# A change to a kernel

A Trainium2 kernel in Tile. Each change is traced through the code before it is run; then its result is given, and at the end why.

## The inputs

The reference program's inputs, by name, type and shape:

~~~text
x: float32 [4, 256, 256]
ctx_2048: float32 [4, 64, 256]
itok_BxS_0_1023: int32 [4, 256]
L0_xattn_ln_w: float32 [256]
L0_xattn_ln_b: float32 [256]
L0_xattn_wq: float32 [2048, 256]
L0_xattn_wq_scale: float32 []
L0_xattn_q_in_scale: float32 [256]
L0_xattn_wqx: float32 [2048, 256]
L0_xattn_wqx_scale: float32 []
L0_xattn_qx_in_scale: float32 [256]
L0_xattn_wk: float32 [1024, 256]
L0_xattn_wk_scale: float32 []
L0_xattn_k_in_scale: float32 [256]
L0_xattn_wv: float32 [1024, 256]
L0_xattn_wv_scale: float32 []
L0_xattn_v_in_scale: float32 [256]
L0_xattn_w_kv_x: float32 [2048, 256]
L0_xattn_qln_w: float32 [128]
L0_xattn_qln_b: float32 [128]
L0_xattn_kln_w: float32 [128]
L0_xattn_kln_b: float32 [128]
L0_xattn_qxln_w: float32 [128]
L0_xattn_qxln_b: float32 [128]
L0_xattn_kxln_w: float32 [128]
L0_xattn_kxln_b: float32 [128]
L0_xattn_wproj: float32 [256, 4096]
L0_xattn_proj_w_scale: float32 []
L0_xattn_proj_in_scale: float32 []
L0_xattn_proj_smooth: float32 [4096]
L0_ffn_gate_weight: float32 [32, 256]
L0_ffn_gate_up_proj: float32 [32, 192, 256]
L0_ffn_down_proj: float32 [32, 256, 96]
L0_ffn_similarity: float32 [32, 32]
L1_xattn_W_kvc: float32 [256, 64]
L1_xattn_W_dq: float32 [256, 96]
L1_xattn_W_uq: float32 [96, 2048]
L1_xattn_W_qr: float32 [96, 1024]
L1_xattn_W_uk: float32 [64, 2048]
L1_xattn_W_kr: float32 [64, 64]
L1_xattn_W_uv: float32 [64, 2048]
L1_xattn_W_o: float32 [2048, 256]
L1_ffn_wq_gate: int32 [704, 256]
L1_ffn_s_gate: float32 [704]
L1_ffn_wq_up: int32 [704, 256]
L1_ffn_s_up: float32 [704]
L1_ffn_wq_down: int32 [256, 704]
L1_ffn_s_down: float32 [256]
~~~

## The kernel

This version passes the check below. Parts that the changes do not touch are left out, as marked.

~~~python
import math
from contextlib import ExitStack
import concourse.bass as bass
from concourse import mybir
from concourse.masks import make_identity
F32 = mybir.dt.float32
F32R = mybir.dt.float32r
BF16 = mybir.dt.bfloat16
U16 = mybir.dt.uint16
U32 = mybir.dt.uint32
I32 = mybir.dt.int32
AF = mybir.ActivationFunctionType
# ... lines 13 to 15 left out
P = 128
B, S, H = 4, 256, 256
SC = 64
NT = B * S // P
KC = H // P
EPS = 1e-5
NH, D = 16, 128
# ... lines 23 to 27 left out
KVC, QC, R = 64, 96, 64
# ... lines 29 to 32 left out
COLS = {}
_at = 0
for _name, _n in (
    ("ln_w", 2), ("ln_b", 2), ("in_scale", 8),
    ("qln_w", 1), ("qln_b", 1), ("kln_w", 1), ("kln_b", 1),
    ("qxln_w", 1), ("qxln_b", 1), ("kxln_w", 1), ("kxln_b", 1),
    ("smooth", 32), ("s_gate", HC), ("s_up", HC),
    ("ws", 4), ("proj_in", 1), ("proj_w", 1),
):
    COLS[_name] = (_at, _n)
    _at += _n
NCOL = _at
def build(tc, ctx, t, out):
    nc = tc.nc
    const = ctx.enter_context(tc.tile_pool(name="const", bufs=1))
    small = ctx.enter_context(tc.tile_pool(name="small", bufs=3))
    ln = ctx.enter_context(tc.tile_pool(name="ln", bufs=2))
    psum = ctx.enter_context(tc.tile_pool(name="psum", bufs=8, space=PSUM))
    def bank(name):
        return psum.tile([P, 512], F32, tag="bank", name=name)
    xs = const.tile([P, NT, H], F32, name="xs")
    for n in range(NT):
        nc.sync.dma_start(xs[:, n, :], t["x"][n * P : (n + 1) * P, :])
    cols = const.tile([P, NCOL], F32, name="cols")
    nc.sync.dma_start(cols[:], t["cols"])
    ctxT = const.tile([P, KC, B * SC], F32, name="ctxT")
    nc.sync.dma_start(ctxT[:], t["ctxT"].rearrange("(k p) n -> p k n", p=P))
    def col(name, i=0, rows=P):
        at = COLS[name][0] + i
        return cols[:rows, at : at + 1]
    ident = const.tile([P, P], F32, name="ident")
    make_identity(nc, ident[:])
    mhalf = const.tile([P, 16], F32, name="mhalf")
    nc.gpsimd.memset(mhalf[:], -0.5)
# ... lines 67 to 71 left out
        nc.sync.dma_start(simb[j * NE : (j + 1) * NE, j * NE : (j + 1) * NE], t["sim"])
    def rstd_of(dst, var, name):
        n = var.shape[-1]
        ve = small.tile([P, n], F32, tag="ve", name=f"ve_{name}")
        nc.vector.tensor_scalar(ve[:], var, EPS, None, ALU.add)
        nc.gpsimd.tensor_tensor(dst, ve[:], mhalf[:, :n], ALU.pow)
    def layer_norm(dst, src, name):
        st = small.tile([P, 6], F32, tag="ln_st", name=f"ln_st_{name}")
        nc.vector.bn_stats(st[:], src)
        mv = small.tile([P, 2], F32, tag="ln_mv", name=f"ln_mv_{name}")
        nc.vector.bn_aggr(mv[:], st[:])
        rs = small.tile([P, 1], F32, tag="ln_rs", name=f"ln_rs_{name}")
        rstd_of(rs[:], mv[:, 1:2], name)
        nc.vector.tensor_scalar(dst, src, mv[:, 0:1], rs[:], ALU.subtract, ALU.mult)
    def transposed_rows(dst, name):
        for m in range(NT // 2):
            ps = bank(f"ps_{name}_{m}")
            psv = ps[:].rearrange("p (n k s) -> p n k s", n=2, k=KC)
            for i in range(2):
                n = 2 * m + i
                xn = ln.tile([P, H], F32, tag="xn", name=f"xn_{name}_{n}")
                layer_norm(xn[:], xs[:, n, :], f"{name}_{n}")
                for k in range(KC):
                    nc.tensor.transpose(psv[:, i, k, :], xn[:, k * P : (k + 1) * P], ident[:])
            dv = dst[:, :, 2 * m * P : (2 * m + 2) * P].rearrange("p k (n s) -> p n k s", n=2)
            for i in range(2):
                if i == 0:
                    nc.vector.tensor_copy(dv[:, i], psv[:, i])
                else:
                    nc.scalar.copy(dv[:, i], psv[:, i])
    def fp8_round(pool, dst, yb, shape, name):
        nc.vector.tensor_scalar(yb, yb, FP8_MAX, -FP8_MAX, ALU.min, ALU.max)
        cb = pool.tile([P, *shape], BF16, tag="fp8_c", bufs=2, name=f"fp8_c_{name}")
        nc.vector.tensor_scalar(cb[:].bitcast(U16), yb.bitcast(U16), 0x7F80, None, ALU.bitwise_and)
        nc.vector.tensor_scalar(cb[:], cb[:], 2.0**-6, 1.5 * 2.0**4, ALU.max, ALU.mult)
        nc.vector.tensor_tensor(yb, yb, cb[:], ALU.add)
        nc.gpsimd.tensor_tensor(dst, yb, cb[:], ALU.subtract)
    def softmax_rows(dst, src, scale, name):
        mx = small.tile([P, 8], F32, tag="sr_mx", name=f"sr_mx_{name}")
        nc.vector.tensor_reduce(mx[:], src, AX.X, ALU.max)
        nc.vector.tensor_tensor(dst, src, mx[:].unsqueeze(2).to_broadcast([P, 8, SC]), ALU.subtract)
        nc.scalar.activation(dst, dst, AF.Exp, scale=scale)
        sm = small.tile([P, 8], F32, tag="sr_sm", name=f"sr_sm_{name}")
        nc.vector.tensor_reduce(sm[:], dst, AX.X, ALU.add)
        nc.vector.reciprocal(sm[:], sm[:])
        nc.gpsimd.tensor_tensor(dst, dst, sm[:].unsqueeze(2).to_broadcast([P, 8, SC]), ALU.mult)
    with ExitStack() as l0:
        one = l0.enter_context(tc.tile_pool(name="l0one", bufs=1))
        wraw = l0.enter_context(tc.tile_pool(name="l0raw", bufs=2))
        wpool = l0.enter_context(tc.tile_pool(name="l0w", bufs=1))
        unit = l0.enter_context(tc.tile_pool(name="l0unit", bufs=2))
        stage = l0.enter_context(tc.tile_pool(name="l0stage", bufs=3))
        quant = l0.enter_context(tc.tile_pool(name="l0quant", bufs=2))
        prob = l0.enter_context(tc.tile_pool(name="l0prob", bufs=2))
# ... lines 126 to 131 stand in the diff
            cols[:, COLS["in_scale"][0] : COLS["in_scale"][0] + 8].rearrange("p (j k) -> p j k", k=KC),
            cols[:, COLS["ws"][0] : COLS["ws"][0] + 4].unsqueeze(2).to_broadcast([P, 4, KC]),
            ALU.mult,
        )
        r_sm = one.tile([P, 32], F32, name="r_sm")
        nc.vector.reciprocal(r_sm[:], cols[:, COLS["smooth"][0] : COLS["smooth"][0] + 32])
        pscale = one.tile([P, 1], F32, name="pscale")
        nc.vector.tensor_tensor(pscale[:], col("proj_in"), col("proj_w"), ALU.mult)
        qaff = one.tile([P, 4], F32, name="qaff")
        for i, name in enumerate(("qln_w", "qln_b", "qxln_w", "qxln_b")):
            nc.vector.tensor_scalar(qaff[:, i : i + 1], col(name), isd, None, ALU.mult)
        def halves(dst, src, j, name):
            for k in range(src.shape[1]):
                if j is None:
                    nc.scalar.copy(dst[:, k, 0, :], src[:, k, :])
                    nc.gpsimd.tensor_tensor(dst[:, k, 1, :], src[:, k, :], dst[:, k, 0, :].bitcast(F32), ALU.subtract)
                else:
                    nc.scalar.mul(dst[:, k, 0, :], src[:, k, :], sw[:, j, k : k + 1])
                    nc.vector.scalar_tensor_tensor(
# ... lines 151 to 161 stand in the diff
                at = (j * NH + 4 * c) * D
                nc.sync.dma_start(w[:], t["wproj"][at : at + 4 * D, :].rearrange("(h p) n -> p h n", p=P))
# ... lines 164 to 170 stand in the diff
        def output_weights(c):
            w = wpool.tile([P, 8, 2, H], F32R, tag="wp", name=f"wp2_{c}")
            for j in range(2):
# ... lines 174 to 224 stand in the diff
                cut = slice(h * D, (h + 1) * D)
                nc.scalar.activation(
                    qn[:, cut], src[:, cut], AF.Identity,
# ... lines 228 to 274 stand in the diff
                c, b = self.c, self.b
                name = f"{c}_{b}_{i}"
# ... lines 277 to 283 stand in the diff
                            nc.tensor.matmul(
                                dst, xq[:, j, k, tok], wt[:, k, m, :],
# ... lines 286 to 303 stand in the diff
                ps = []
                for i in range(2):
                    name = f"{self.name}_{g}_{i}"
                    sc = bank(f"ps_s_{name}")
                    for h in range(2):
                        nc.tensor.matmul(
                            sc[:, h * S : (h + 1) * S], self.qT[:, 2 * g + h, i * P : (i + 1) * P], self.kT[:, g, :],
                            start=True, stop=True,
                        )
                    nc.vector.tensor_reduce(
                        mx[:, 2 * i : 2 * i + 2], sc[:].rearrange("p (h s) -> p h s", h=2), AX.X, ALU.max, negate=True
                    )
                    p = prob.tile([P, 2, S], F32, tag="p", bufs=5, name=f"p_{name}")
                    ps.append(p)
                    for h in range(2):
                        at = slice(2 * i + h, 2 * i + h + 1)
                        nc.scalar.activation(
                            p[:, h, :], sc[:, h * S : (h + 1) * S], AF.Exp, bias=mx[:, at], accum_out=sm[:, at]
                        )
                rc = small.tile([P, 4], F32, tag="rc", name=f"rc_{self.name}_{g}")
                nc.vector.reciprocal(rc[:], sm[:])
                for i in range(2):
                    for h in range(2):
                        at = slice(2 * i + h, 2 * i + h + 1)
                        nc.gpsimd.tensor_scalar(ps[i][:, h, :], ps[i][:, h, :], rc[:, at], 1.0, ALU.mult, ALU.mult)
                self.ps[g] = ps
            def weighted(self, g):
                c, b, name = self.c, self.b, f"{self.name}_{g}"
                if self.cats[0] is None:
                    self.cats[0] = quant.tile([P, 4, S], BF16, tag="fp8_y", bufs=3, name=f"cat_{c}_{b}_0")
                ps = self.ps.pop(g)
                pT = prob.tile([P, 2, 2, S], F32, tag="pT", bufs=2, name=f"pT_{name}")
                for i in range(2):
                    pt = bank(f"ps_pt_{name}_{i}")
                    for m in range(2):
                        for h in range(2):
                            at = (2 * m + h) * P
                            nc.tensor.transpose(pt[:, at : at + P], ps[i][:, h, m * P : (m + 1) * P], ident[:])
                    nc.scalar.copy(
                        pT[:, :, :, i * P : (i + 1) * P], pt[:].rearrange("p (m h s) -> p m h s", m=2, h=2)
                    )
                self.pT = pT
            def gather(self, g):
                c, b = self.c, self.b
                o = bank(f"ps_o_{self.name}_{g}")
                for m in range(2):
                    nc.tensor.matmul(
                        o[:], self.v[:, m, g * D : (g + 1) * D], self.pT[:, m].rearrange("p h s -> p (h s)"),
                        start=(m == 0), stop=(m == 1),
                    )
                for h in range(2):
# ... lines 355 to 361 stand in the diff
                for i in range(2):
# ... lines 363 to 369 stand in the diff
            def cross_transpose(self):
                pt = bank(f"ps_xt_{self.name}")
                ptv = pt[:].rearrange("p (g s) -> p g s", g=2)
                for i in range(2):
                    for g in range(2):
                        at = 4 * i + 2 * g
                        nc.tensor.transpose(
                            ptv[:, g, i * P : (i + 1) * P], self.px[:, at : at + 2, :].rearrange("p h s -> p (h s)"), ident[:]
# ... lines 378 to 384 stand in the diff
                for g in range(2):
# ... lines 386 to 392 stand in the diff
                    for h in range(2):
                        hh = 2 * g + h
# ... lines 395 to 461 stand in the diff
    NK = B * SC
    def load(pool, name, shape, dtype=F32):
        a = pool.tile(shape, dtype, name=f"w_{name}")
        src = t[name]
        if len(shape) == 3:
            src = src.rearrange("(k p) n -> p k n", p=P)
        nc.sync.dma_start(a[:], src)
        return a
    mk = keep.tile([QC, B, NH, SC], F32, name="mk")
    vo = keep.tile([P, B, NP, H], F32, name="vo")
    krblk = keep.tile([P, B, 2, SC], F32, name="krblk")
    bad = keep.tile([P, NT, SC], F32, name="bad")
    with ExitStack() as l0:
        one = l0.enter_context(tc.tile_pool(name="moe1", bufs=1))
        work = l0.enter_context(tc.tile_pool(name="moe", bufs=3))
        wts = l0.enter_context(tc.tile_pool(name="moew", bufs=3))
        early = l0.enter_context(ExitStack())
        set1 = early.enter_context(tc.tile_pool(name="l1set", bufs=1))
        set2 = early.enter_context(tc.tile_pool(name="l1setw", bufs=2))
        w_kvc, w_uk = load(set1, "W_kvc2", [P, KC, 2 * KVC]), load(set1, "W_uk", [KVC, NH * D])
        w_uqT = load(set1, "W_uqT", [P, NH, QC])
        w_kr, w_krs = load(set1, "W_kr", [KVC, P]), load(set1, "W_krs", [KVC, P])
        cos, sin = load(keep, "cos", [P, S]), load(keep, "sin", [P, S])
        w_uvT, w_o = load(set1, "W_uvT2", [P, NH, 2 * KVC]), load(set1, "W_o", [P, NH, H])
        sel = one.tile([3 * NE, EC, P], BF16, name="sel")
        nc.sync.dma_start(sel[:], t["sel"].rearrange("e (c p) -> e c p", p=P))
        segi = load(keep, "seg", [P, NT], I32)
        identb = one.tile([P, P], BF16, name="identb")
        nc.vector.tensor_copy(identb[:], ident[:])
        offd = one.tile([P, P], F32, name="offd")
        nc.vector.tensor_scalar(offd[:], ident[:], -1.0, 1.0, ALU.mult, ALU.add)
        nc.vector.tensor_tensor(simb[:], simb[:], offd[:], ALU.mult)
        nc.vector.tensor_tensor(simb[:], simb[:], ident[:], ALU.add)
        iota = one.tile([P, NE], F32, name="iota")
        nc.gpsimd.iota(iota[:], [[1, NE]], base=0, channel_multiplier=0, allow_small_or_imprecise_dtypes=True)
        xT = one.tile([P, KC, B * S], F32, name="moe_xT")
        transposed_rows(xT, "m")
        ps = bank("ps_router")
        lg = ps[:, : NT * NE].rearrange("p (n e) -> p n e", n=NT)
        for n in range(NT):
            for k in range(KC):
                nc.tensor.matmul(
                    lg[:, n, :], xT[:, k, n * P : (n + 1) * P], gateT[:, k, :], start=(k == 0), stop=(k == KC - 1)
                )
        pr = one.tile([P, NT, NE], F32, name="pr")
        m8 = one.tile([P, NT], F32, name="m8")
        nc.vector.tensor_reduce(m8[:], lg, AX.X, ALU.max)
        nc.vector.tensor_tensor(pr[:], lg, m8[:].unsqueeze(2).to_broadcast([P, NT, NE]), ALU.subtract)
        nc.scalar.activation(pr[:], pr[:], AF.Exp)
        nc.vector.tensor_reduce(m8[:], pr[:], AX.X, ALU.add)
        nc.vector.reciprocal(m8[:], m8[:])
        nc.vector.tensor_tensor(pr[:], pr[:], m8[:].unsqueeze(2).to_broadcast([P, NT, NE]), ALU.mult)
        tv = one.tile([P, NT, TOPK], F32, name="tv")
        ti = one.tile([P, NT, TOPK], U32, name="ti")
# ... lines 516 to 518 left out
        tif = one.tile([P, NT * TOPK], F32, name="tif")
        nc.vector.tensor_copy(tif[:], ti[:].rearrange("p n k -> p (n k)"))
        oh = one.tile([P, NT, TOPK, NE], F32, name="oh")
        ohv = oh[:].rearrange("p n k e -> p (n k) e")
        nc.vector.tensor_tensor(
            ohv,
            tif[:].unsqueeze(2).to_broadcast([P, NT * TOPK, NE]),
            iota[:].unsqueeze(1).to_broadcast([P, NT * TOPK, NE]),
            ALU.is_equal,
        )
        wt = one.tile([P, NT, TOPK], F32, name="wt")
        nc.vector.tensor_reduce(m8[:], tv[:], AX.X, ALU.add)
        nc.vector.tensor_scalar(m8[:], m8[:], 1e-12, None, ALU.max)
        nc.vector.reciprocal(m8[:], m8[:])
        nc.vector.tensor_tensor(wt[:], tv[:], m8[:].unsqueeze(2).to_broadcast([P, NT, TOPK]), ALU.mult)
        cand = one.tile([P, NT, NSEL, NSEL], F32, name="cand")
        for m in range(2):
            pt = bank(f"ps_oh_{m}")
# ... lines 537 to 541 left out
            ohT = work.tile([P, 512], F32, tag="ohT", bufs=2, name=f"ohT_{m}")
            nc.scalar.copy(ohT[:], pt[:])
            rows = bank(f"ps_sim_{m}")
            for i in range(4):
                n = 4 * m + i
                cut = slice(i * P, (i + 1) * P)
                nc.tensor.matmul(rows[:, cut], ohT[:, cut], simb[:], start=True, stop=True)
                pd = work.tile([P, NSEL, NSEL, NE], F32, tag="pd", bufs=2, name=f"pd_{n}")
                nc.vector.tensor_tensor(
                    pd[:],
                    rows[:, cut].rearrange("p (j e) -> p j e", j=NSEL).unsqueeze(2).to_broadcast([P, NSEL, NSEL, NE]),
                    oh[:, n, :NSEL, :].unsqueeze(1).to_broadcast([P, NSEL, NSEL, NE]),
                    ALU.mult,
                )
                nc.vector.tensor_reduce(cand[:, n], pd[:], AX.X, ALU.add)
        cv = cand[:].rearrange("p n j i -> p (n j) i")
        NJ = NT * NSEL
        best = one.tile([P, NJ], F32, name="best")
        nc.vector.tensor_reduce(best[:], cv, AX.X, ALU.max)
        eq = one.tile([P, NJ, NSEL], F32, name="eq")
        nc.vector.tensor_tensor(eq[:], cv, best[:].unsqueeze(2).to_broadcast([P, NJ, NSEL]), ALU.is_equal)
        left = one.tile([P, NJ], F32, name="left")
        nc.vector.tensor_scalar(left[:], eq[:, :, 0], -1.0, 1.0, ALU.mult, ALU.add)
        for i in range(1, NSEL):
            nc.vector.tensor_tensor(eq[:, :, i], eq[:, :, i], left[:], ALU.mult)
            if i < NSEL - 1:
                nc.vector.tensor_tensor(left[:], left[:], eq[:, :, i], ALU.subtract)
        wu = one.tile([P, NJ], F32, name="wu")
        wuv = wu[:].rearrange("p (n j) -> p n j", n=NT)
        nc.vector.tensor_scalar(wu[:], best[:], THRESHOLD, None, ALU.is_ge)
        nc.vector.tensor_tensor(wuv, wuv, wt[:, :, NSEL:], ALU.mult)
        nc.vector.tensor_tensor(wt[:, :, NSEL:], wt[:, :, NSEL:], wuv, ALU.subtract)
        nc.vector.tensor_tensor(eq[:], eq[:], wu[:].unsqueeze(2).to_broadcast([P, NJ, NSEL]), ALU.mult)
        gain = one.tile([P, NT, NSEL], F32, name="gain")
        nc.vector.tensor_reduce(gain[:], eq[:].rearrange("p (n j) i -> p n i j", n=NT), AX.X, ALU.add)
        nc.vector.tensor_tensor(wt[:, :, :NSEL], wt[:, :, :NSEL], gain[:], ALU.add)
        nc.vector.tensor_tensor(
            ohv, ohv, wt[:].rearrange("p n k -> p (n k)").unsqueeze(2).to_broadcast([P, NT * TOPK, NE]), ALU.mult
        )
        cw = one.tile([P, NT, NE], F32, name="cw")
        nc.vector.tensor_reduce(cw[:], oh[:].rearrange("p n k e -> p n e k"), AX.X, ALU.add)
        ps = bank("ps_kvc")
        for k in range(KC):
            nc.tensor.matmul(ps[:, :NK], w_kvc[:, k, :], ctxT[:, k, :], start=(k == 0), stop=(k == KC - 1))
        kvT = set1.tile([KVC, NK], F32, name="kvT")
        nc.scalar.copy(kvT[:], ps[:KVC, :NK])
        kvblk = set1.tile([P, B, 2, SC], F32, name="kvblk")
        nc.gpsimd.memset(kvblk[:], 0.0)
        for i in range(2):
            rows = slice(i * KVC, (i + 1) * KVC)
# ... lines 592 to 642 left out
        ps = bank("ps_kr")
# ... lines 644 to 647 left out
        for dst, tab, at in ((kr, cos, 0), (kr2, sin, NK)):
# ... lines 649 to 657 left out
        for i in range(2):
            rows = slice(i * R, (i + 1) * R)
# ... lines 660 to 692 left out
            pt = psum.tile([P, 512], BF16, tag="bank", name=f"ps_cw_{m}")
# ... lines 694 to 725 left out
        for half in range(2):
# ... lines 727 to 737 left out
            for m in range(2):
                xb = xs[:, 4 * half + 2 * m : 4 * half + 2 * m + 2, :].rearrange("p n d -> p (n d)")
                nc.vector.tensor_tensor(xb, ys[m][:], xb, ALU.add)
    late = ctx.enter_context(tc.tile_pool(name="late", bufs=1))
    with ExitStack() as l1:
        one = l1.enter_context(tc.tile_pool(name="l1one", bufs=1))
        work = l1.enter_context(tc.tile_pool(name="l1", bufs=2))
# ... lines 745 to 747 left out
        for half in range(2):
# ... lines 749 to 753 left out
        def rotated(b, hg):
# ... lines 755 to 757 left out
            for wt, tab, dst in ((w_qr, cos, qr), (w_qrs, sin, qr2)):
                ps = bank(f"ps_qr_{b}_{hg}")
                for i in range(2):
                    at = (2 * hg + i) * P
# ... lines 762 to 772 left out
        def scores(b, i, hh, qrs):
            mine = slice(i * P, (i + 1) * P)
            sc = bank(f"ps_ls_{b}_{i}_{hh}")
            nc.tensor.matmul(
                sc[:], qcT[:, (2 * b + i) * P : (2 * b + i + 1) * P],
                mk[:, b, 8 * hh : 8 * hh + 8, :].rearrange("p h s -> p (h s)"), start=True, stop=False,
            )
            for j in range(4):
                nc.tensor.matmul(
                    sc[:, j * P : (j + 1) * P], qrs[2 * hh + j // 2][:, j % 2, mine],
                    krblk[:, b].rearrange("p i s -> p (i s)"), start=False, stop=(j == 3),
                )
            p = work.tile([P, 8, SC], F32, tag="p", bufs=4, name=f"l1p_{b}_{i}_{hh}")
            nc.vector.tensor_tensor(
                p[:], sc[:].rearrange("p (h s) -> p h s", h=8),
                bad[:, 2 * b + i, :].unsqueeze(1).to_broadcast([P, 8, SC]), ALU.add,
            )
            softmax_rows(p[:], p[:], 1.0, f"l1_{b}_{i}_{hh}")
            return p
        def weighted(b, i, ps_):
            y = bank(f"ps_ly_{b}_{i}")
            for hh, p in enumerate(ps_):
                pt = bank(f"ps_lt_{b}_{i}_{hh}")
                for j in range(4):
                    nc.tensor.transpose(
                        pt[:, j * P : (j + 1) * P], p[:, 2 * j : 2 * j + 2, :].rearrange("p h s -> p (h s)"), ident[:]
                    )
                pT = work.tile([P, 4, P], F32, tag="pT", bufs=3, name=f"l1pT_{b}_{i}_{hh}")
                nc.scalar.copy(pT[:].rearrange("p j s -> p (j s)"), pt[:])
                for j in range(4):
                    nc.tensor.matmul(
                        y[:, :H], pT[:, j, :], vo[:, b, 4 * hh + j, :],
                        start=(hh == 0 and j == 0), stop=(hh == 1 and j == 3),
                    )
            n = 2 * b + i
            nc.vector.tensor_tensor(xs[:, n, :], y[:, :H], xs[:, n, :], ALU.add)
        waiting = []
        qrs = [rotated(0, hg) for hg in range(4)]
        for b in range(B):
            for i in range(2):
# ... lines 813 to 815 left out
                if waiting:
                    weighted(*waiting.pop())
                waiting.append((b, i, ps_))
        weighted(*waiting.pop())
    with ExitStack() as l1:
        one = l1.enter_context(tc.tile_pool(name="ffn1", bufs=1))
        work = l1.enter_context(tc.tile_pool(name="ffn", bufs=2))
        def less_zero_point(name, shape):
            qi = late.tile(shape, I32, name=f"i_{name}")
            wf = one.tile(shape, F32, name=f"w_{name}")
            rows = t[name].shape[0]
# ... lines 827 to 841 left out
        for half in range(2):
# ... lines 843 to 857 left out
        for half, hT in enumerate(hidden):
# ... lines 859 to 870 left out
def _layout(inputs):
# ... lines 872 to 900 left out
    half = R // 2
# ... lines 902 to 952 left out
~~~

## The check

Each version is built for the chip and then run in the instruction-level simulator with its race detector on. The run must end, and the outputs must be finite and agree with the reference within bounds. A version can fail by a data race, a semaphore race, a deadlock, NaN or inf, wrong values, a read of memory that it has not written, or a refusal by the build. The simulator fills memory that was never written with NaN and refuses most reads of bytes that still belong to an earlier tile. Tile gives a tile its slot at its first write; tiles of one tag take their slots in the order in which the code first writes them, while other ready work may be reordered; a deadlock over slots is found when the kernel is built. The race detector takes semaphore waits and drains, with what follows from them, as order. Queue order serves between TensorE's matmuls and transposes, except in the row-tile case below; on another engine it does not order a compute instruction's write after an earlier compute instruction's read, whatever the distance. It also counts as data races, when nothing orders them, two engines on one PSUM bank and 32-partition quadrant, reads included; two matmuls from different row tiles of one tiling mode into one bank and quadrant; and two Pool instructions in which different Q7 cores both read or both write the same 16 partitions, the cores being counted from each operand's start partition. A wait on an engine's compute instruction covers its earlier compute instructions. Most reads of SBUF or PSUM bytes last written under another tensor's name are refused, padding included.

## Change 1, to the kernel above

~~~diff
--- before.py
+++ after.py
@@ -126,6 +126,14 @@
         isd = 1.0 / math.sqrt(D)
         r_in = one.tile([P, 8], F32, name="r_in")
         nc.vector.reciprocal(r_in[:], cols[:, COLS["in_scale"][0] : COLS["in_scale"][0] + 8])
+        w_in = one.tile([P, 8], F32, name="w_in")
+        b_in = one.tile([P, 8], F32, name="b_in")
+        for dst, name in ((w_in, "ln_w"), (b_in, "ln_b")):
+            at = COLS[name][0]
+            nc.vector.tensor_tensor(
+                dst[:].rearrange("p (j k) -> p j k", k=KC), r_in[:].rearrange("p (j k) -> p j k", k=KC),
+                cols[:, at : at + KC].unsqueeze(1).to_broadcast([P, 4, KC]), ALU.mult,
+            )
         sw = one.tile([P, 4, KC], F32, name="sw")
         nc.vector.tensor_tensor(
             sw[:],
@@ -151,11 +159,13 @@
                         dst[:, k, 1, :], src[:, k, :], sw[:, j, k : k + 1], dst[:, k, 0, :].bitcast(F32), ALU.mult, ALU.subtract
                     )
         raws = {}
+        def load_raw(c, name, wide):
+            w = wraw.tile([P, KC, wide], F32, tag=f"raw{wide}", bufs=2 if wide == 512 else 4, name=f"{name}_{c}")
+            nc.sync.dma_start(w[:], t[name][:, c * wide : (c + 1) * wide].rearrange("(k p) n -> p k n", p=P))
+            raws[c, name] = w
         def load_weights(c):
-            for name, wide in (("wq", 512), ("wqx", 512), ("wk", 256), ("wv", 256), ("wkx", 256), ("wvx", 256)):
-                w = wraw.tile([P, KC, wide], F32, tag=f"raw{wide}", name=f"{name}_{c}")
-                nc.sync.dma_start(w[:], t[name][:, c * wide : (c + 1) * wide].rearrange("(k p) n -> p k n", p=P))
-                raws[c, name] = w
+            for name, wide in (("wq", 512), ("wk", 256), ("wv", 256), ("wqx", 512)):
+                load_raw(c, name, wide)
         def load_output(c):
             for j in range(2):
                 w = wraw.tile([P, 4, H], F32, tag="raw512", name=f"wp_{c}_{j}")
@@ -164,7 +174,7 @@
                 raws[c, "wp", j] = w
         def weights(c):
             w = {}
-            for j, (name, wide) in enumerate((("wq", 512), ("wqx", 512), ("wk", 256), ("wv", 256))):
+            for j, name, wide in ((0, "wq", 512), (2, "wk", 256), (3, "wv", 256), (1, "wqx", 512)):
                 w[name] = wpool.tile([P, KC, 2, wide], F32R, tag=name, name=f"{name}2_{c}")
                 halves(w[name], raws.pop((c, name)), j, f"{name}_{c}")
             return w
@@ -174,51 +184,52 @@
                 halves(w[:, 4 * j : 4 * j + 4], raws.pop((c, "wp", j)), None, f"wp_{c}_{j}")
             return w
         xq = one.tile([P, 4, KC, B * S], F32R, name="xq")
-        def quantize(b):
+        def normed_twice(dst, src, name):
+            st = small.tile([P, 6], F32, tag="ln_st", name=f"ln_st_{name}")
+            nc.vector.bn_stats(st[:], src)
+            mv = small.tile([P, 2], F32, tag="ln_mv", name=f"ln_mv_{name}")
+            nc.vector.bn_aggr(mv[:], st[:])
+            ve = small.tile([P, 1], F32, tag="ve", name=f"ve_{name}")
+            nc.vector.tensor_scalar(ve[:], mv[:, 1:2], 1.0 + EPS, EPS * EPS, ALU.mult, ALU.add)
+            rs = small.tile([P, 1], F32, tag="ln_rs", name=f"ln_rs_{name}")
+            nc.gpsimd.tensor_tensor(rs[:], ve[:], mhalf[:, :1], ALU.pow)
+            nc.vector.tensor_scalar(dst, src, mv[:, 0:1], rs[:], ALU.subtract, ALU.mult)
+        def rows(b):
             ps = bank(f"ps_ln_{b}")
             psv = ps[:].rearrange("p (k n s) -> p k n s", k=KC, n=2)
             for i in range(2):
                 n = 2 * b + i
                 xn = ln.tile([P, H], F32, tag="xn", name=f"xn_a_{n}")
-                layer_norm(xn[:], xs[:, n, :], f"a_{n}")
-                layer_norm(xn[:], xn[:], f"a2_{n}")
+                normed_twice(xn[:], xs[:, n, :], f"a_{n}")
                 for k in range(KC):
                     nc.tensor.transpose(psv[:, k, i, :], xn[:, k * P : (k + 1) * P], ident[:])
-            lnT = ln.tile([P, KC, S], F32, tag="lnT", name=f"lnT_{b}")
-            for k in range(KC):
-                nc.vector.tensor_scalar(
-                    lnT[:, k, :], ps[:, k * S : (k + 1) * S], col("ln_w", k), col("ln_b", k), ALU.mult, ALU.add
-                )
-            for half in range(2):
-                yb = quant.tile([P, 2, KC, S], BF16, tag="fp8_y", bufs=3, name=f"xy_{b}_{half}")
-                for i in range(2):
-                    for k in range(KC):
-                        j = (2 * half + i) * KC + k
-                        nc.scalar.mul(yb[:, i, k, :], lnT[:, k, :], r_in[:, j : j + 1])
-                fp8_round(
-                    quant,
-                    xq[:, 2 * half : 2 * half + 2, :, b * S : (b + 1) * S],
-                    yb[:],
-                    [2, KC, S],
-                    f"x_{b}_{half}",
-                )
-        def head_norms(st, n, name):
-            sm = small.tile([P, n], F32, tag="hn_sm", name=f"hn_sm_{name}")
-            nc.gpsimd.tensor_tensor(sm[:], st[:, :, 1], st[:, :, 4], ALU.add)
+            return ps
+        def quantize(b, half, ps):
+            yb = quant.tile([P, 2, KC, S], BF16, tag="fp8_y", bufs=3, name=f"xy_{b}_{half}")
+            for i in range(2):
+                for k in range(KC):
+                    j = (2 * half + i) * KC + k
+                    nc.scalar.activation(
+                        yb[:, i, k, :], ps[:, k * S : (k + 1) * S], AF.Identity,
+                        bias=b_in[:, j : j + 1], scale=w_in[:, j : j + 1],
+                    )
+            fp8_round(quant, xq[:, 2 * half : 2 * half + 2, :, b * S : (b + 1) * S], yb[:], [2, KC, S], f"x_{b}_{half}")
+        def head_norms(st, n, cuts, name):
+            ms = small.tile([P, n, 2], F32, tag="hn_ms", name=f"hn_ms_{name}")
+            nc.vector.tensor_tensor(ms[:], st[:, :, 1:3], st[:, :, 4:6], ALU.add)
             df = small.tile([P, n], F32, tag="hn_df", name=f"hn_df_{name}")
-            nc.gpsimd.tensor_tensor(df[:], st[:, :, 1], st[:, :, 4], ALU.subtract)
-            m2 = small.tile([P, n], F32, tag="hn_m2", name=f"hn_m2_{name}")
-            nc.gpsimd.tensor_tensor(m2[:], st[:, :, 2], st[:, :, 5], ALU.add)
-            nc.gpsimd.tensor_tensor(df[:], df[:], df[:], ALU.mult)
+            nc.vector.tensor_tensor(df[:], st[:, :, 1], st[:, :, 4], ALU.subtract)
+            nc.vector.scalar_tensor_tensor(df[:], df[:], D / 4.0, df[:], ALU.mult, ALU.mult)
             var = small.tile([P, n], F32, tag="hn_var", name=f"hn_var_{name}")
-            nc.vector.scalar_tensor_tensor(var[:], df[:], D / 4.0, m2[:], ALU.mult, ALU.add)
+            nc.vector.tensor_tensor(var[:], df[:], ms[:, :, 1], ALU.add)
             nc.vector.tensor_scalar(var[:], var[:], 1.0 / D, EPS, ALU.mult, ALU.add)
             rs = small.tile([P, n], F32, tag="hn_rs", name=f"hn_rs_{name}")
-            nc.gpsimd.tensor_tensor(rs[:], var[:], mhalf[:, :n], ALU.pow)
             nb = small.tile([P, n], F32, tag="hn_nb", name=f"hn_nb_{name}")
-            nc.vector.scalar_tensor_tensor(nb[:], sm[:], -0.5, rs[:], ALU.mult, ALU.mult)
+            for a, z in cuts:
+                nc.gpsimd.tensor_tensor(rs[:, a:z], var[:, a:z], mhalf[:, a:z], ALU.pow)
+                nc.vector.scalar_tensor_tensor(nb[:, a:z], ms[:, a:z, 0], -0.5, rs[:, a:z], ALU.mult, ALU.mult)
             return rs, nb
-        def normed_transpose(dst, src, nh, rs, nb, at, w, b, name):
+        def normed_transpose(dst, src, nh, rs, nb, at, w, b, name, split=None):
             qn = stage.tile([P, 4 * D], F32, tag="qn", name=f"qn_{name}")
             ps = bank(f"ps_t_{name}")
             for h in range(nh):
@@ -228,47 +239,52 @@
                     bias=nb[:, at + h : at + h + 1], scale=rs[:, at + h : at + h + 1],
                 )
                 nc.tensor.transpose(ps[:, cut], qn[:, cut], ident[:])
-            nc.vector.tensor_scalar(
-                dst, ps[:, : nh * D].rearrange("p (h s) -> p h s", h=nh), w, b, ALU.mult, ALU.add
-            )
-        ctx2 = one.tile([P, KC, B, 2, SC], F32, name="ctx2")
+            if split is None:
+                made = ps[:, : nh * D].rearrange("p (h s) -> p h s", h=nh)
+            else:
+                made = ps[:, : nh * D].rearrange("p (m g s) -> p m g s", m=split[0], g=split[1])
+            nc.vector.tensor_scalar(dst, made, w, b, ALU.mult, ALU.add)
+        ctx2 = prob.tile([P, KC, B, 2, SC], F32, tag="pT", bufs=2, name="ctx2")
         for i in range(2):
             nc.gpsimd.tensor_copy(ctx2[:, :, :, i, :], ctxT[:].rearrange("p k (b s) -> p k b s", b=B))
+        kxs = one.tile([P, 4, 2, B * SC], F32, name="kxs")
+        vxs = one.tile([P, 4, B, 256], F32, name="vxs")
         def context(c):
             wkx, wvx = raws.pop((c, "wkx")), raws.pop((c, "wvx"))
-            kxT = unit.tile([P, 2, B * SC], F32, tag="kxT", name=f"kxT_{c}")
+            ps = bank(f"ps_kx_{c}")
             for m in range(2):
-                ps = bank(f"ps_kx_{c}_{m}")
                 for k in range(KC):
                     nc.tensor.matmul(
-                        ps[:, :256], ctxT[:, k, m * P : (m + 1) * P], wkx[:, k, :], start=(k == 0), stop=(k == KC - 1)
-                    )
-                st = small.tile([P, 2, 6], F32, tag="kx_st", name=f"kx_st_{c}_{m}")
-                for g in range(2):
-                    nc.vector.bn_stats(st[:, g, :], ps[:, g * D : (g + 1) * D])
-                rs, nb = head_norms(st, 2, f"kx_{c}_{m}")
-                normed_transpose(
-                    kxT[:, :, m * P : (m + 1) * P], ps, 2, rs, nb, 0, col("kxln_w"), col("kxln_b"), f"kx_{c}_{m}"
-                )
-            vx = unit.tile([P, B, 256], F32, tag="vx", name=f"vx_{c}")
+                        ps[:, m * 256 : (m + 1) * 256], ctxT[:, k, m * P : (m + 1) * P], wkx[:, k, :],
+                        start=(k == 0), stop=(k == KC - 1),
+                    )
+            st = small.tile([P, 4, 6], F32, tag="kx_st", name=f"kx_st_{c}")
+            for g in range(4):
+                nc.vector.bn_stats(st[:, g, :], ps[:, g * D : (g + 1) * D])
+            rs, nb = head_norms(st, 4, [(0, 4)], f"kx_{c}")
             for m in range(2):
-                ps = bank(f"ps_vx_{c}_{m}")
+                pv = bank(f"ps_vx_{c}_{m}")
                 for i in range(2):
                     b = 2 * m + i
                     for k in range(KC):
                         nc.tensor.matmul(
-                            ps[:, i * 256 : (i + 1) * 256], ctx2[:, k, b].rearrange("p i s -> p (i s)"), wvx[:, k, :],
+                            pv[:, i * 256 : (i + 1) * 256], ctx2[:, k, b].rearrange("p i s -> p (i s)"), wvx[:, k, :],
                             start=(k == 0), stop=(k == KC - 1),
                         )
-                nc.scalar.copy(vx[:, 2 * m : 2 * m + 2, :].rearrange("p b n -> p (b n)"), ps[:])
-            return kxT, vx
+                nc.scalar.copy(vxs[:, c, 2 * m : 2 * m + 2, :].rearrange("p b n -> p (b n)"), pv[:])
+            yield
+            normed_transpose(
+                kxs[:, c].rearrange("p g (m s) -> p m g s", m=2), ps, 4, rs, nb, 0, col("kxln_w"), col("kxln_b"),
+                f"kx_{c}", (2, 2),
+            )
+            yield
         class Unit:
             def __init__(self, c, b):
                 self.c, self.b, self.name = c, b, f"{c}_{b}"
                 self.qT = unit.tile([P, 4, S], F32, tag="qT", name=f"qT_{c}_{b}")
                 self.qxT = unit.tile([P, 4, S], F32, tag="qxT", name=f"qxT_{c}_{b}")
                 self.kT = unit.tile([P, 2, S], F32, tag="kT", name=f"kT_{c}_{b}")
-                self.v = unit.tile([P, 2, 256], F32, tag="v", name=f"v_{c}_{b}")
+                self.v = unit.tile([P, 2, 256], F32, tag="v", bufs=3, name=f"v_{c}_{b}")
                 self.made, self.ps = {}, {}
                 self.cats, self.catq = [None, None], [None, None]
             def project(self, i, w):
@@ -277,7 +293,7 @@
                 tok = slice((2 * b + i) * P, (2 * b + i + 1) * P)
                 pq, pqx, pkv = bank(f"ps_q_{name}"), bank(f"ps_qx_{name}"), bank(f"ps_kv_{name}")
                 for dst, j, wt in (
-                    (pq[:], 0, w["wq"]), (pqx[:], 1, w["wqx"]), (pkv[:, :256], 2, w["wk"]), (pkv[:, 256:], 3, w["wv"])
+                    (pq[:], 0, w["wq"]), (pkv[:, :256], 2, w["wk"]), (pkv[:, 256:], 3, w["wv"]), (pqx[:], 1, w["wqx"])
                 ):
                     for k in range(KC):
                         for m in range(2):
@@ -286,18 +302,18 @@
                                 start=(k == 0 and m == 0), stop=(k == KC - 1 and m == 1),
                             )
                 st = small.tile([P, 10, 6], F32, tag="st", name=f"st_{name}")
-                for src, at, nh in ((pq, 0, 4), (pqx, 4, 4), (pkv, 8, 2)):
+                for src, at, nh in ((pq, 0, 4), (pkv, 4, 2), (pqx, 6, 4)):
                     for h in range(nh):
                         nc.vector.bn_stats(st[:, at + h, :], src[:, h * D : (h + 1) * D])
                 nc.scalar.copy(self.v[:, i, :], pkv[:, 256:])
-                self.made[i] = (pq, pqx, pkv, *head_norms(st, 10, name))
+                self.made[i] = (pq, pqx, pkv, *head_norms(st, 10, [(0, 6), (6, 10)], name))
             def transpose(self, i):
                 name = f"{self.name}_{i}"
                 mine = slice(i * P, (i + 1) * P)
                 pq, pqx, pkv, rs, nb = self.made.pop(i)
                 normed_transpose(self.qT[:, :, mine], pq, 4, rs, nb, 0, qaff[:, 0:1], qaff[:, 1:2], f"q_{name}")
-                normed_transpose(self.kT[:, :, mine], pkv, 2, rs, nb, 8, col("kln_w"), col("kln_b"), f"k_{name}")
-                normed_transpose(self.qxT[:, :, mine], pqx, 4, rs, nb, 4, qaff[:, 2:3], qaff[:, 3:4], f"qx_{name}")
+                normed_transpose(self.kT[:, :, mine], pkv, 2, rs, nb, 4, col("kln_w"), col("kln_b"), f"k_{name}")
+                normed_transpose(self.qxT[:, :, mine], pqx, 4, rs, nb, 6, qaff[:, 2:3], qaff[:, 3:4], f"qx_{name}")
             def scores(self, g):
                 mx = small.tile([P, 4], F32, tag="mx", name=f"mx_{self.name}_{g}")
                 sm = small.tile([P, 4], F32, tag="sm", name=f"sm_{self.name}_{g}")
@@ -355,7 +371,7 @@
                     hh = 2 * g + h
                     j = 4 * c + hh
                     nc.scalar.mul(self.cats[0][:, hh, :], o[:, h * S : (h + 1) * S], r_sm[:, j : j + 1])
-            def cross_scores(self, kxT):
+            def cross_scores(self):
                 c, b = self.c, self.b
                 sc = bank(f"ps_xs_{c}_{b}")
                 scv = sc[:].rearrange("p (j s) -> p j s", j=8)
@@ -363,7 +379,7 @@
                     for h in range(4):
                         nc.tensor.matmul(
                             scv[:, 4 * i + h, :], self.qxT[:, h, i * P : (i + 1) * P],
-                            kxT[:, h // 2, b * SC : (b + 1) * SC], start=True, stop=True,
+                            kxs[:, c, h // 2, b * SC : (b + 1) * SC], start=True, stop=True,
                         )
                 self.px = prob.tile([P, 8, SC], F32, tag="px", bufs=2, name=f"px_{c}_{b}")
                 softmax_rows(self.px[:], scv, 1.0, f"x_{c}_{b}")
@@ -378,7 +394,7 @@
                         )
                 self.pxT = prob.tile([P, 2, S], F32, tag="pxT", bufs=2, name=f"pxT_{self.name}")
                 nc.vector.tensor_copy(self.pxT[:], ptv)
-            def cross_gather(self, vx):
+            def cross_gather(self):
                 c, b = self.c, self.b
                 self.cats[1] = quant.tile([P, 4, S], BF16, tag="fp8_y", bufs=3, name=f"cat_{c}_{b}_1")
                 os = [bank(f"ps_xo_{c}_{b}_{h}") for h in range(2)]
@@ -386,7 +402,7 @@
                     for h in range(2):
                         rows = slice(h * SC, (h + 1) * SC)
                         nc.tensor.matmul(
-                            os[h][:, g * S : (g + 1) * S], vx[rows, b, g * D : (g + 1) * D], self.pxT[rows, g, :],
+                            os[h][:, g * S : (g + 1) * S], vxs[rows, c, b, g * D : (g + 1) * D], self.pxT[rows, g, :],
                             start=True, stop=True,
                         )
                 for g in range(2):
@@ -395,67 +411,98 @@
                         j = NH + 4 * c + hh
                         nc.scalar.mul(self.cats[1][:, hh, :], os[h][:, g * S : (g + 1) * S], r_sm[:, j : j + 1])
             def round(self, j):
-                self.catq[j] = quant.tile([P, 4, S], F32R, tag="fp8_q", bufs=4, name=f"catq_{self.name}_{j}")
+                self.catq[j] = quant.tile([P, 4, S], F32R, tag=f"fp8_q{j}", bufs=1, name=f"catq_{self.name}_{j}")
                 fp8_round(quant, self.catq[j][:], self.cats[j][:], [4, S], f"cat_{self.name}_{j}")
-            def output(self, wp):
-                y = bank(f"ps_y_{self.name}")
+            def output(self, j, wp):
+                if j == 1:
+                    self.y = bank(f"ps_y_{self.name}")
                 for i in range(2):
-                    for n in range(8):
-                        j, h = 1 - n // 4, n % 4
+                    for h in range(4):
                         for m in range(2):
                             nc.tensor.matmul(
-                                y[:, i * H : (i + 1) * H], self.catq[j][:, h, i * P : (i + 1) * P],
-                                wp[:, 4 * j + h, m, :], start=(n == 0 and m == 0), stop=(n == 7 and m == 1),
+                                self.y[:, i * H : (i + 1) * H], self.catq[j][:, h, i * P : (i + 1) * P],
+                                wp[:, 4 * j + h, m, :], start=(j == 1 and i == 0 and h == 0 and m == 0),
+                                stop=(j == 0 and h == 3 and m == 1), skip_group_check=True,
                             )
-                xb = xs[:, 2 * self.b : 2 * self.b + 2, :].rearrange("p n d -> p (n d)")
-                nc.vector.scalar_tensor_tensor(xb, y[:], pscale[:], xb, ALU.mult, ALU.add)
+                if j == 0:
+                    xb = xs[:, 2 * self.b : 2 * self.b + 2, :].rearrange("p n d -> p (n d)")
+                    nc.vector.scalar_tensor_tensor(xb, self.y[:], pscale[:], xb, ALU.mult, ALU.add)
         order = [(c, b) for c in range(4) for b in range(B)]
-        w, wp, kv, us = {}, {}, {}, {}
+        w, wp, us = {}, {}, {}
+        load_raw(0, "wkx", 256)
+        load_raw(0, "wvx", 256)
         load_weights(0)
-        quantize(0)
+        ps = rows(0)
+        quantize(0, 0, ps)
         w[0] = weights(0)
-        kv[0] = context(0)
+        quantize(0, 1, ps)
+        kx = [context(0)]
+        next(kx[0])
+        ps = rows(1)
+        us[0] = Unit(0, 0)
+        us[0].project(0, w[0])
+        next(kx[0])
+        for c in range(1, 4):
+            load_raw(c, "wkx", 256)
+            load_raw(c, "wvx", 256)
         load_output(0)
+        quantize(1, 0, ps)
+        us[0].transpose(0)
+        us[0].project(1, w[0])
+        quantize(1, 1, ps)
+        kx.append(context(1))
+        next(kx[1])
+        us[0].transpose(1)
+        next(kx[1])
         wp[0] = output_weights(0)
-        us[0] = Unit(0, 0)
-        for i in range(2):
-            us[0].project(i, w[0])
-            us[0].transpose(i)
-        for u, (c, b) in enumerate(order):
-            now, last = us[u], us.pop(u - 1, None)
-            after = None
+        for u in range(len(order) + 1):
+            now, last, after = us.get(u), us.pop(u - 1, None), None
+            c, b = order[u] if now else (None, None)
             if u + 1 < len(order):
-                if c == 0 and b + 1 < B:
-                    quantize(b + 1)
                 after = us[u + 1] = Unit(*order[u + 1])
                 after.project(0, w[after.c])
-            now.scores(0)
-            now.cross_scores(kv[c][0])
             if last is not None:
-                last.output(wp[last.c])
-                if last.c != c:
+                last.weighted(1)
+                last.cross_transpose()
+            if now is not None:
+                now.scores(0)
+            if last is not None:
+                last.gather(1)
+                last.cross_gather()
+                last.round(0)
+            if now is not None:
+                now.cross_scores()
+            if last is not None:
+                last.round(1)
+            if u < 2:
+                kx.append(context(u + 2))
+                next(kx[-1])
+                ps = rows(u + 2)
+                quantize(u + 2, 0, ps)
+            if after is not None:
+                after.transpose(0)
+                after.project(1, w[after.c])
+            if u < 2:
+                next(kx[-1])
+                quantize(u + 2, 1, ps)
+            if b == 0 and c < 3:
+                load_weights(c + 1)
+            if b == 2 and c < 3:
+                w[c + 1] = weights(c + 1)
+            if now is not None:
+                now.scores(1)
+                now.weighted(0)
+            if last is not None:
+                last.output(1, wp[last.c])
+            if now is not None:
+                now.gather(0)
+            if last is not None:
+                last.output(0, wp[last.c])
+                if now is not None and last.c != c:
                     load_output(c)
                     wp[c] = output_weights(c)
             if after is not None:
-                after.transpose(0)
-                after.project(1, w[after.c])
-            now.scores(1)
-            now.weighted(0)
-            now.cross_transpose()
-            now.gather(0)
-            now.cross_gather(kv[c][1])
-            now.round(1)
-            if b == 1 and c < 3:
-                load_weights(c + 1)
-            if after is not None:
                 after.transpose(1)
-            now.weighted(1)
-            if b == 2 and c < 3:
-                w[c + 1] = weights(c + 1)
-                kv[c + 1] = context(c + 1)
-            now.gather(1)
-            now.round(0)
-        us.pop(len(order) - 1).output(wp[3])
     keep = ctx.enter_context(tc.tile_pool(name="l1keep", bufs=1))
     scale = 1.0 / math.sqrt(D + R)
     NP = NH // 2
~~~

### Trace

1. Hunks in order.
 - `w_in`, `b_in`: two [P,8] tiles, r_in times ln_w / ln_b.
 - `load_raw`: tags raw512 (bufs 2) and raw256 (bufs 4); `load_weights` now loads wq, wk, wv, wqx; wkx/wvx are loaded separately.
 - `weights`: same tiles, order wq, wk, wv, wqx.
 - `normed_twice`, `rows`, `quantize(b, half, ps)`: a bank held across two halves; lnT is gone.
 - `head_norms`: hn_ms, column cuts. `normed_transpose`: `split`.
 - `ctx2` moves to prob tag "pT"; kxs, vxs hold all four c; `context` is a generator.
 - Unit: v bufs 3; k statistics at columns 4-5, qx at 6-9.
 - `fp8_q0`/`fp8_q1` with bufs 1; `output(j, wp)` in two parts over one bank.
 - The driver loop is rewritten: 17 trips, `last` finishing inside the next trip.

2. Affine fold. Formerly (xn*ln_w + ln_b)*r_in; now ScalarE computes xn*w_in + b_in from PSUM with [P,1] pointers. Column j = 2*(2*half+i)+k indexes "(j k)", and ln_w is broadcast over j. The values agree. PSUM read by ScalarE is allowed.

3. Double norm. After one norm the variance is v/(v+e). The second factor is 1/sqrt(v/(v+e)+e), and the product is 1/sqrt(v+e*v+e*e). The code forms `(1+EPS)*v + EPS*EPS`, then pow -0.5. Equal; the second mean is zero up to rounding.

4. Head statistics. `st[:, :, 1:3] + st[:, :, 4:6]` gives summed means and summed M2. df*D/4*df + M2, over D, plus EPS matches the former formula. cuts (0,6),(6,10) cover all ten columns, and transposes read 0, 4 and 6, matching the bn_stats positions. mhalf has 16 columns. GpSimd touches only SBUF here.

5. Output accumulation. start is true only at j=1, i=0, h=0, m=0. The Trainium skill's PSUM page says that first_mm clears the bits of the whole bank on the written quadrants, so i=1's first matmul finds clear bits and overwrites, and j=0 then accumulates. `now.gather(0)` between the parts uses another bank. Closed by the single `start`.

6. PSUM holds, trip 0: project(0) holds 3, kx holds 1, rows holds 1; that leaves 3 for the transposes, whose consumers follow at once. project(1) takes 3 after transpose(0) freed three. Later y holds 1 beside project(1)'s 3. No shortage of eight.

7. SBUF rings. v: units u-1, u, u+1 live, three slots; gather(1) of u-1 comes before the next project. ctx2 keeps one of two pT slots until context(3) in trip 1; only one pT is live at a time before that, since gather follows weighted. fp8_q0/q1: written by round, read by output within the same trip. hn_rs: project(0), context, project(1) make three, and the first is released by transpose(0). p: at most four of five.

8. raw256: wkx0, wvx0, wk0, wv0 fill four. wkx1..wvx3 are six loads; wkx3 waits for context(1), which needs neither wkx3 nor wp. wk1 in trip 0 reuses what context(2) freed just before it. No cycle.

9. raw512, two slots. Writers, in code order: `load_weights(c)` writes wq_c and wqx_c; `load_output(c)` writes wp_c_0 and wp_c_1. Readers: `weights(c)` and `output_weights(c)`.
 - Prologue: wq_0, wqx_0 (read by weights(0)); wp_0_0, wp_0_1 (read by output_weights(0)).
 - Trip 0 (c=0, b=0): wq_1, wqx_1; read in trip 2 by weights(1).
 - Trip 4 (c=1, b=0): `if b == 0 and c < 3: load_weights(c + 1)` writes wq_2 and wqx_2, filling both slots. Later in the same trip `if now is not None and last.c != c: load_output(c)` asks for wp_1_0 and wp_1_1.
 Can wp_1_0 get a slot? Only when wq_2 or wqx_2 is read, by `weights(2)`, called at `b == 2`, trip 6. In the passing code the load stood at `b == 1`, one trip after load_output, so the wp pair went first.

10. Is that a mere delay, or a cycle? Follow what weights(2) needs.
 - `halves` writes tiles of wpool tags wq and wqx, bufs 1. The slot of w[1]["wq"] is released only after the last projection of c=1, unit 7's `after.project(1, w[after.c])`, in trip 6. The same holds for wqx.
 - That projection writes bank tiles. All PSUM tiles share the tag "bank", and first writes within a tag keep code order.
 - Trip 5 has `last.output(1, wp[last.c])` with last = unit 4, c=1, whose first matmul is the first write of bank `ps_y_1_0`. It reads wp[1].
 - wp[1] is written by output_weights(1), which reads raws wp_1_0 and wp_1_1.
 So wp_1_0 waits for weights(2), which waits for unit 7's projection, whose banks come after ps_y_1_0, which waits for wp[1], which waits for wp_1_0. The cycle closes.

11. Could reordering break it? The wp loads cannot pass wq_2 and wqx_2, since tag order is code order. Unit 7's banks cannot pass ps_y_1_0 for the same reason. wpool has one slot for each weight tag, so weights(2) cannot use a second copy. No printed line offers another way out. Nothing here depends on timing.

12. Remaining places. wp tag, bufs 1: wp[1] follows `last.output(0, wp[0])` of unit 3 in trip 4, so that order is sound. cross_gather's row halves use os[0] and os[1], separate banks for the two row tiles. kxs split: psum is (m g s) and the destination view "p m g s", matching. Trip 16: now is None, so b and c are None and the conditions on them are false.

13. Weighing. Arithmetic, bank flags and the other rings close. The raw512 cycle is met at trip 4 on every schedule, and slot deadlocks are found when the kernel is built, before any simulated access. The forecast is a deadlock over slots: wp_1_0 stuck behind wq_2 and wqx_2.

Verdict before the run: it deadlocks (chance of passing: 4 in 100).

### Result

The version deadlocked.

~~~text
DeadlockException: Deadlock detected!
Tile wk2_2_2817 (needed by I-2818, InstActivation from kernel.py::157) is waiting for a slot of tag 'wk' of pool 'l0w' (bufs=1); all of that tag's slots are held by wk2_1_1500.
Tile wv2_2_2822 (needed by I-2823, InstActivation from kernel.py::157) is waiting for a slot of tag 'wv' of pool 'l0w' (bufs=1); all of that tag's slots are held by wv2_1_1505.
Tile wp_1_0_2232 (needed by I-2233, InstDMACopy from kernel.py::173) is waiting for a slot of tag 'raw512' of pool 'l0raw' (bufs=2); all of that tag's slots are held by wq_2_2149, wqx_2_2155.
Tile wq2_2_2812 (needed by I-2813, InstActivation from kernel.py::157) is waiting for a slot of tag 'wq' of pool 'l0w' (bufs=1); all of that tag's slots are held by wq2_1_1495.
Tile wqx2_2_2827 (needed by I-2828, InstActivation from kernel.py::157) is waiting for a slot of tag 'wqx' of pool 'l0w' (bufs=1); all of that tag's slots are held by wqx2_1_1510.
If the tiles on a line above must be live at the same time, raise bufs= for their tag or give some of them another tag.
  line 997, in kernel: nc, arrays = program(inputs)
  line 992, in program: with tile.TileContext(nc) as tc, ExitStack() as ctx:
~~~

## Trying a fix

Steps 9 and 10 found this fault. The message shows `wp_1_0` waiting on raw512 (bufs=2), held by `wq_2` and `wqx_2`, while `wq2_2` and `wqx2_2` wait on single slots held by `wq2_1` and `wqx2_1`. Trip 4's `b == 0` load set it off; it must follow `load_output(1)`.

~~~diff
--- before.py
+++ after.py
@@ -486,5 +486,5 @@
                 next(kx[-1])
                 quantize(u + 2, 1, ps)
-            if b == 0 and c < 3:
+            if b == 1 and c < 3:
                 load_weights(c + 1)
             if b == 2 and c < 3:
~~~

The wp pair now takes raw512 in trips 4, 8 and 12, ahead of the next wq and wqx in trips 5 and 9, read in trips 6 and 10. For raw256, `context(3)` in trip 1 precedes the wk_1 and wv_1 loads, so four slots suffice. No space is added. A later fault, in the SBUF total or a race check, may have been hidden; the counts of the other rings and banks close, so passing is likely. Chance of passing: 86 in 100.

The patched version passed the check.

The run confirms that the slot cycle is gone and that no race or wrong value lay behind it; the patched version was not run on a chip. The patch cures the fault for the check. It gives up the loads one trip earlier. The cause's "it must follow `load_output(1)`" holds only for the two shared slots; a separate tag for the wp pair would also break the cycle, if SBUF has room for it, and is untried. Loading at `b == 0` after `output_weights(c)` is untried.

## Why change 1 failed

The deciding rule comes from the check: tiles of one tag are first written in the order of the code, so a tile first written later in the code cannot pass an earlier one to a slot of that tag. The original kernel loaded at `b == 1`, one trip after its `load_output` at the change of c, and that order protected the two `raw512` slots.

On a chip. The build stops while the instructions are being ordered, so no program exists and nothing reaches a chip.

The trace in hindsight. Steps 9 and 10 decided it, and both hold. Recounting the trips confirms unit 4's output in trip 5 and unit 7's last projection in trip 6.

The message adds wk and wv, held in the same way as wq and wqx. It does not name the `bank` link of steps 10 and 11, which stays an inference from code order.

The failing build stopped before simulation. The patched version passed, which supports the arithmetic and accumulation claims of steps 2 to 5 in the simulator, within the check's bounds, and shows no second fault there.

To carry over. When a change moves a prefetch earlier in a software-pipelined loop, list the first writes of its slot tag in code order. Where the prefetched tiles can hold all the slots that a later tile of that tag could take, check that their reader does not depend on that later tile.
